# A change to a kernel

A Trainium2 kernel in raw Bass. Each change is traced through the code before it is run; then its result is given, and at the end why.

## The inputs

From the reference program:

~~~python
kernel_name = 'mk_vit_tower_d1_tok_img1024_r4_75a554'
~~~

The reference program's inputs, by name, type and shape:

~~~text
x: float32 [64, 3, 224, 224]
L0_tok_W: float32 [256, 768]
L0_tok_b: float32 [256]
L0_attn_qk: float32 [256, 256]
L0_attn_ov: float32 [256, 256]
L0_ffn_W_r: float32 [256, 256]
L0_ffn_W_k: float32 [256, 256]
L0_ffn_W_v: float32 [256, 256]
L0_ffn_mu_r: float32 [256]
L0_ffn_mu_k: float32 [256]
~~~

## The kernel

This version passes the check below.

~~~python
from contextlib import ExitStack
import concourse.bass as bass
from concourse import mybir
import numpy as np
F32 = mybir.dt.float32
F32R = mybir.dt.float32r
ALU = mybir.AluOpType
ACT = mybir.ActivationFunctionType
AX = mybir.AxisListType
N, CH, IMG, PS, D = 64, 3, 224, 16, 256
G = IMG // PS
T = G * G
TT = T // 2
PAIR = 2 * T
DC = D // 128
PIXELS = CH * PS * PS
PC = PIXELS // 128
PG = PC // 2
STEPS = N // 2
SCALE = 1.0 / 16.0
EPS = 1e-5
MASKED = -(2.0 ** 126)
UNROLL = 2
PEELED = 5
LOOPED = (STEPS - 2 - PEELED) // UNROLL * UNROLL
LAST = 3
class At:
    def __init__(self, off, base=None):
        self.off, self.base = off, base
    def __add__(self, k):
        return At(self.off + k, self.base)
    def times(self, k, c=0):
        return k * self.off + c if self.base is None else self.base * k + (k * self.off + c)
def due(count):
    return not isinstance(count, int) or count > 0
def live(s):
    if s.base is not None:
        return True, True, True, True, True
    k = s.off
    return k + 1 < STEPS, k < STEPS, 1 <= k <= STEPS, 2 <= k <= STEPS + 1, 3 <= k <= STEPS + 2
def block_kernel(nc, x, Wp, b, qk, ov, Wr, Wk, Wv, mu_r, mu_k, pos, out):
    with ExitStack() as ctx:
        def sb(name, shape, dt=F32):
            return ctx.enter_context(nc.sbuf_tensor(name, shape, dt))
        def ps(name):
            return ctx.enter_context(nc.psum_tensor(name, [128, 2, 512], F32))
        def sem(name):
            return ctx.enter_context(nc.semaphore(name))
        ident = sb("ident", [128, 128])
        mask_f = sb("mask_f", [TT, TT])
        ident_r = sb("ident_r", [TT, TT], F32R)
        mask_r = sb("mask_r", [TT, TT], F32R)
        minus_half = sb("minus_half", [TT, 4])
        bias = sb("bias", [128, DC])
        pos_s = sb("pos_s", [128, DC])
        mur = sb("mur", [128, DC])
        muk = sb("muk", [128, DC])
        raw_p = sb("raw_p", [128, PC, D])
        WpH, WpL = sb("WpH", [128, PC, D], F32R), sb("WpL", [128, PC, D], F32R)
        raw = [sb(f"raw_{n}", [128, DC, D]) for n in ("qk", "ov", "Wr", "Wk", "Wv")]
        qkH, qkL = sb("qkH", [128, DC, D], F32R), sb("qkL", [128, DC, D], F32R)
        ovH, ovL = sb("ovH", [128, DC, D], F32R), sb("ovL", [128, DC, D], F32R)
        WrH, WrL = sb("WrH", [128, DC, D], F32R), sb("WrL", [128, DC, D], F32R)
        WkH, WkL = sb("WkH", [128, DC, D], F32R), sb("WkL", [128, DC, D], F32R)
        WvH, WvL = sb("WvH", [128, DC, D], F32R), sb("WvL", [128, DC, D], F32R)
        mix_weights = list(zip(raw, (qkH, ovH, WrH, WkH, WvH), (qkL, ovL, WrL, WkL, WvL)))
        pix = [sb(f"pix{k}", [128, PC, PAIR]) for k in range(2)]
        patH, patL = sb("patH", [128, PC, PAIR], F32R), sb("patL", [128, PC, PAIR], F32R)
        hT = sb("hT", [128, DC, PAIR])
        h = [sb(f"h{k}", [TT, 4, D]) for k in range(2)]
        xn = [sb(f"xn{k}", [TT, 4, D]) for k in range(2)]
        xnTH, xnTL = sb("xnTH", [128, DC, PAIR], F32R), sb("xnTL", [128, DC, PAIR], F32R)
        qH, qL = sb("qH", [128, DC, PAIR], F32R), sb("qL", [128, DC, PAIR], F32R)
        P = sb("P", [TT, 2, 3 * TT])
        PT = sb("PT", [TT, 2, 3 * TT])
        aH, aL = sb("aH", [128, DC, PAIR], F32R), sb("aL", [128, DC, PAIR], F32R)
        h2 = [sb(f"h2_{k}", [TT, 4, D]) for k in range(2)]
        xn2 = sb("xn2", [TT, 4, D])
        x2T = sb("x2T", [128, DC, 2, T + 1])
        dif = sb("dif", [128, DC, PAIR])
        xr, xk = sb("xr", [128, DC, PAIR]), sb("xk", [128, DC, PAIR])
        xrH, xrL = sb("xrH", [128, DC, PAIR], F32R), sb("xrL", [128, DC, PAIR], F32R)
        xkH, xkL = sb("xkH", [128, DC, PAIR], F32R), sb("xkL", [128, DC, PAIR], F32R)
        kk = sb("kk", [128, DC, PAIR])
        kkH, kkL = sb("kkH", [128, DC, PAIR], F32R), sb("kkL", [128, DC, PAIR], F32R)
        gate = sb("gate", [128, DC, PAIR])
        res = [sb(f"res{k}", [TT, 4, D]) for k in range(2)]
        stat = {v: sb(f"stat{v}", [TT, 4, 6]) for v in "XY"}
        mean_gap = {v: sb(f"mean_gap{v}", [TT, 4]) for v in "XY"}
        neg_mean2 = {v: sb(f"neg_mean2{v}", [TT, 4]) for v in "XY"}
        m2_eps = {v: sb(f"m2_eps{v}", [TT, 4]) for v in "XY"}
        var_eps = {v: sb(f"var_eps{v}", [TT, 4]) for v in "XY"}
        neg_mean = {v: sb(f"neg_mean{v}", [TT, 4]) for v in "XY"}
        rstd = {v: sb(f"rstd{v}", [TT, 4]) for v in "XY"}
        shift = {v: sb(f"shift{v}", [TT, 4]) for v in "XY"}
        neg_max = sb("neg_max", [TT, 2, 2])
        exp_bias = sb("exp_bias", [TT, 2, 2])
        row_sum = sb("row_sum", [TT, 2, 2])
        row_inv = sb("row_inv", [TT, 2, 2])
        psX, psW, psY, psZ = ps("psX"), ps("psW"), ps("psY"), ps("psZ")
        s_wp = [sem(f"wp_loaded{g}") for g in range(PG)]
        s_first = [sem(f"first_pair_loaded{g}") for g in range(PG)]
        s_w = [sem(f"weight_loaded{n}") for n in range(5)]
        s_cols = sem("columns_loaded")
        s_z0 = sem("memsets")
        s_const = sem("pool_constants")
        s_round = sem("ident_and_mask_rounded")
        s_zero = sem("x2T_zeroed")
        s_bias = sem("bias_summed")
        s_wph, s_wpl = sem("wp_high"), sem("wp_low")
        s_wh, s_wl = sem("weights_high"), sem("weights_low")
        s_pix = [sem(f"pix_loaded{k}") for k in range(2)]
        s_zh, s_zl = sem("patches_high"), sem("patches_low")
        s_zl_pool = sem("patches_low_by_pool")
        s_zp, s_ze = sem("embed_pe"), sem("embedded")
        s_x1, s_x2, s_x3, s_x4, s_x5, s_x6, s_x7 = (sem(f"x{k}_pe") for k in range(1, 8))
        s_h = sem("h_in_token_layout")
        s_bn = {v: sem(f"bn{v}") for v in "XY"}
        s_parts = {v: sem(f"variance_parts{v}") for v in "XY"}
        s_var = {v: sem(f"var{v}") for v in "XY"}
        s_rstd = {v: sem(f"rstd_done{v}") for v in "XY"}
        s_shift = {v: sem(f"shift_done{v}") for v in "XY"}
        s_norm = {v: sem(f"normed{v}_by_scalar") for v in "XY"}
        s_norm_dve = {v: sem(f"normed{v}_by_vector") for v in "XY"}
        s_x2h, s_x2l = sem("xnT_high"), sem("xnT_low")
        s_x3h, s_x3l = sem("q_high"), sem("q_low")
        s_max, s_ebias, s_exp, s_inv, s_prob = (
            sem("neg_max_done"), sem("exp_bias_done"), sem("exp_done"), sem("inverse_done"), sem("probs"))
        s_pt = sem("probsT")
        s_x6h, s_x6l = sem("attended_high"), sem("attended_low")
        s_h2 = sem("h2_done")
        s_y2, s_y3r, s_y3k, s_y4, s_y5 = (sem(f"y{k}_pe") for k in ("2", "3r", "3k", "4", "5"))
        s_x2T, s_dif = sem("x2T_done"), sem("dif_done")
        s_xr, s_xk = sem("xr_done"), sem("xk_done")
        s_xrh, s_xkh, s_xrl, s_xkl = sem("xr_high"), sem("xk_high"), sem("xr_low"), sem("xk_low")
        s_tanh, s_relu, s_kk, s_kkh, s_kkl = (
            sem("tanh_done"), sem("relu_done"), sem("square_done"), sem("square_high"), sem("square_low"))
        s_gated, s_sum = sem("gated"), sem("result")
        s_out = [sem(f"stored{k}") for k in range(2)]
        block = ctx.enter_context(nc.Block())
        def schedule(eng, prologue, step):
            prologue()
            for s in range(PEELED):
                step(At(s), s)
            with eng.Fori(0, LOOPED, UNROLL) as base:
                for j in range(UNROLL):
                    step(At(PEELED + j, base), PEELED + j)
            for s in range(PEELED + LOOPED, STEPS + LAST):
                step(At(s), s)
        @block.sync
        def _(sp):
            def prologue():
                for g in range(PG):
                    sp.dma_start(pix[0][:, 2 * g:2 * g + 2, :], x[0, :, 2 * g:2 * g + 2, :]).then_inc(s_first[g], 16)
                sp.dma_start(pix[1][:], x[1]).then_inc(s_pix[1], 16)
            def step(s, k):
                Z, X, U, V, W = live(s)
                w = s + -3
                if s.base is not None or s.off + 2 < STEPS:
                    pair = (s + 2).times(1)
                    if s.base is not None:
                        pair = nc.s_assert_within(pair, 0, STEPS - 1, skip_runtime_bounds_check_because=
                                                  "the loop's last step is STEPS - 3")
                    sp.wait_ge(s_zp, s.times(DC, DC))
                    src = x[bass.ds(pair, 1)].rearrange("n p c t -> p (n c) t")
                    sp.dma_start(pix[k % 2][:], src).then_inc(s_pix[k % 2], 16)
                if W:
                    sp.wait_ge(s_sum, w.times(2, 2))
                    dst = out[bass.ds(w.times(1), 1)].rearrange("w t p d -> p (w t) d")
                    sp.dma_start(dst, res[(k - 3) % 2][:]).then_inc(s_out[(k - 3) % 2], 16)
            schedule(sp, prologue, step)
            for k in range(2):
                sp.wait_ge(s_out[k], 16 * (STEPS // 2))
        @block.gpsimd
        def _(pool):
            def prologue():
                pool.memset(ident[:], 0.0).then_inc(s_z0, 1)
                pool.memset(mask_f[:], 0.0).then_inc(s_z0, 1)
                pool.memset(minus_half[:], -0.5).then_inc(s_const, 1)
                pool.wait_ge(s_z0, 2)
                pool.affine_select(out=ident[:], in_=ident[:], compare_op=ALU.not_equal, fill=1.0,
                                   base=0, pattern=[[-1, 128]], channel_multiplier=1).then_inc(s_const, 1)
                pool.affine_select(out=mask_f[:], in_=mask_f[:], compare_op=ALU.is_ge, fill=MASKED,
                                   base=0, pattern=[[-1, TT]], channel_multiplier=1).then_inc(s_const, 1)
                pool.wait_ge(s_const, 3)
            def rstd_of(v, a):
                pool.wait_ge(s_var[v], a.times(1, 1))
                pool.tensor_tensor(rstd[v][:], var_eps[v][:], minus_half[:], ALU.pow).then_inc(s_rstd[v], 1)
                pool.wait_ge(s_rstd[v], a.times(1, 1))
                pool.wait_ge(s_parts[v], a.times(5, 5))
                pool.tensor_tensor(shift[v][:], neg_mean[v][:], rstd[v][:], ALU.mult).then_inc(s_shift[v], 1)
            def low(c, full, high, o):
                return pool.tensor_tensor(o[:, c, :], full[:, c, :], high[:, c, :].bitcast(F32), ALU.subtract)
            def step(s, k):
                Z, X, U, V, W = live(s)
                u, v, w, z = s + -1, s + -2, s + -3, s + 1
                if X:
                    rstd_of("X", s)
                if Z:
                    pool.wait_ge(s_zh, z.times(PG, 2))
                    pool.tensor_tensor(patL[:, 2:4, :], pix[(k + 1) % 2][:, 2:4, :],
                                       patH[:, 2:4, :].bitcast(F32), ALU.subtract).then_inc(s_zl_pool, 1)
                if U:
                    rstd_of("Y", u)
                if V and X:
                    for c in range(DC):
                        pool.wait_ge(s_kkh, v.times(DC, c + 1))
                        low(c, kk, kkH, kkL).then_inc(s_kkl, 1)
                if U and X:
                    for c in range(DC):
                        pool.wait_ge(s_xrh, u.times(DC, c + 1))
                        low(c, xr, xrH, xrL).then_inc(s_xrl, 1)
                if U:
                    for c in range(DC):
                        pool.wait_ge(s_xkh, u.times(DC, c + 1))
                        low(c, xk, xkH, xkL).then_inc(s_xkl, 1)
            schedule(pool, prologue, step)
        @block.scalar
        def _(act):
            def copy(o, i):
                return act.activation(o, i, ACT.Copy)
            def patches_high(k, g):
                return copy(patH[:, 2 * g:2 * g + 2, :], pix[k % 2][:, 2 * g:2 * g + 2, :])
            def tokens(z, m):
                read = z.times(2)
                if due(read):
                    act.wait_ge(s_x1, read)
                act.wait_ge(s_zp, z.times(DC, m + 1))
                act.activation(hT[:, m, :], psZ[:, m, 0:PAIR], ACT.Identity, bias=bias[:, m:m + 1]).then_inc(s_ze, 1)
            def normed(v, a, src, dst):
                act.wait_ge(s_shift[v], a.times(1, 1))
                for t in (0, 1):
                    act.activation(dst[:, t, :], src[:, t, :], ACT.Identity,
                                   bias=shift[v][:, t:t + 1], scale=rstd[v][:, t:t + 1]).then_inc(s_norm[v], 1)
            def highs(a, s_src, src, dst, s_done):
                for c in range(DC):
                    act.wait_ge(s_src, a.times(DC, c + 1))
                    copy(dst[:, c, :], src[:, c, 0:PAIR]).then_inc(s_done, 1)
            def weight_high(n):
                act.wait_ge(s_w[n], 16)
                copy(mix_weights[n][1][:], mix_weights[n][0][:]).then_inc(s_wh, 1)
            def prologue():
                for g in range(PG):
                    act.dma_start(raw_p[:, 2 * g:2 * g + 2, :], Wp[:, 2 * g:2 * g + 2, :]).then_inc(s_wp[g], 16)
                for dst, src in ((pos_s, pos), (bias, b), (mur, mu_r), (muk, mu_k)):
                    act.dma_start(dst[:], src).then_inc(s_cols, 16)
                for n, w in enumerate((qk, ov, Wr, Wk, Wv)):
                    act.dma_start(raw[n][:], w).then_inc(s_w[n], 16)
                for g in range(PG):
                    act.wait_ge(s_wp[g], 16)
                    copy(WpH[:, 2 * g:2 * g + 2, :], raw_p[:, 2 * g:2 * g + 2, :]).then_inc(s_wph, 1)
                    act.wait_ge(s_first[g], 16)
                    patches_high(0, g).then_inc(s_zh, 1)
                weight_high(0)
                act.wait_ge(s_bias, 1)
                for m in range(DC):
                    tokens(At(0), m)
            def step(s, k):
                Z, X, U, V, W = live(s)
                u, v, w, z = s + -1, s + -2, s + -3, s + 1
                def patch_group(g):
                    if Z:
                        if g == 0:
                            act.wait_ge(s_pix[(k + 1) % 2], z.times(8, 8 * ((k + 1) % 2)))
                            act.wait_ge(s_zp, z.times(DC))
                        patches_high(k + 1, g).then_inc(s_zh, 1)
                if U:
                    for i in range(2):
                        act.wait_ge(s_x5, u.times(2, i + 1))
                        copy(PT[:, i, :], psW[0:TT, i, 0:3 * TT]).then_inc(s_pt, 1)
                if X:
                    read = s.times(2, -2)
                    if due(read):
                        act.wait_ge(s_h2, read)
                    for j in range(2):
                        act.wait_ge(s_x1, s.times(2, j + 1))
                        copy(h[k % 2][:, 2 * j:2 * j + 2, :],
                             psX[0:TT, j, :].rearrange("p (t d) -> p t d", t=2)).then_inc(s_h, 1)
                if U:
                    highs(u, s_x6, psW, aH, s_x6h)
                patch_group(0)
                patch_group(1)
                if V:
                    for c in range(DC):
                        act.wait_ge(s_y3r, v.times(DC, c + 1))
                        act.activation(gate[:, c, :], psY[:, c, 0:PAIR], ACT.Tanh, scale=0.5).then_inc(s_tanh, 1)
                patch_group(2)
                if X:
                    normed("X", s, h[k % 2], xn[k % 2])
                if V:
                    for c in range(DC):
                        act.wait_ge(s_y3k, v.times(DC, c + 1))
                        act.activation(kk[:, c, :], psY[:, c, 0:PAIR], ACT.Relu).then_inc(s_relu, 1)
                if X:
                    highs(s, s_x2, psX, xnTH, s_x2h)
                if V:
                    highs(v, s_kk, kk, kkH, s_kkh)
                if U:
                    normed("Y", u, h2[(k - 1) % 2], xn2)
                if Z:
                    tokens(z, 0)
                if X:
                    highs(s, s_x3, psX, qH, s_x3h)
                if k == 0:
                    for n in range(1, 5):
                        weight_high(n)
                if U:
                    mixed = u.times(DC)
                    if due(mixed):
                        act.wait_ge(s_xk, mixed)
                    else:
                        act.wait_ge(s_zero, 1)
                    for c in range(DC):
                        act.wait_ge(s_y2, u.times(DC, c + 1))
                        copy(x2T[:, c, :, 1:T + 1],
                             psY[:, c, 0:PAIR].rearrange("p (i t) -> p i t", i=2)).then_inc(s_x2T, 1)
                    highs(u, s_xr, xr, xrH, s_xrh)
                    highs(u, s_xk, xk, xkH, s_xkh)
                if X:
                    act.wait_ge(s_ebias, s.times(1, 1))
                    for i in range(2):
                        for q in range(2):
                            lo, hi = (0, TT) if q == 0 else (TT, 3 * TT)
                            act.activation(P[:, i, lo:hi], psX[0:TT, i, lo:hi], ACT.Exp,
                                           bias=exp_bias[:, q, i:i + 1], scale=SCALE,
                                           accum_out=row_sum[:, q, i:i + 1]).then_inc(s_exp, 1)
                if Z:
                    tokens(z, 1)
            schedule(act, prologue, step)
        @block.vector
        def _(dve):
            def low(o, full, high):
                return dve.tensor_tensor(o, full, high.bitcast(F32), ALU.subtract)
            def patches_low(k, g):
                two = slice(2 * g, 2 * g + 2)
                return low(patL[:, two, :], pix[k % 2][:, two, :], patH[:, two, :])
            def statistics(v, a, src):
                for t in range(4):
                    if v == "X":
                        dve.wait_ge(s_h, a.times(2, t // 2 + 1))
                    else:
                        dve.wait_ge(s_h2, a.times(2, t // 2 + 1))
                    dve.bn_stats(stat[v][:, t, :], src[:, t, :]).then_inc(s_bn[v], 1)
                mean_e, m2_e, mean_o, m2_o = (stat[v][:, :, j] for j in (1, 2, 4, 5))
                dve.wait_ge(s_bn[v], a.times(4, 4))
                dve.tensor_tensor(mean_gap[v][:], mean_e, mean_o, ALU.subtract).then_inc(s_parts[v], 1)
                dve.scalar_tensor_tensor(neg_mean2[v][:], mean_e, -1.0, mean_o, ALU.mult, ALU.subtract
                                         ).then_inc(s_parts[v], 1)
                dve.scalar_tensor_tensor(m2_eps[v][:], m2_e, D * EPS, m2_o, ALU.add, ALU.add
                                         ).then_inc(s_parts[v], 1)
                dve.wait_ge(s_parts[v], a.times(5, 1))
                dve.scalar_tensor_tensor(mean_gap[v][:], mean_gap[v][:], 0.25, mean_gap[v][:], ALU.mult, ALU.mult
                                         ).then_inc(s_parts[v], 1)
                dve.wait_ge(s_parts[v], a.times(5, 2))
                dve.tensor_scalar_mul(neg_mean[v][:], neg_mean2[v][:], 0.5).then_inc(s_parts[v], 1)
                dve.wait_ge(s_parts[v], a.times(5, 4))
                dve.scalar_tensor_tensor(var_eps[v][:], m2_eps[v][:], 1.0 / D, mean_gap[v][:], ALU.mult, ALU.add
                                         ).then_inc(s_var[v], 1)
            def normed(v, a, src, dst):
                dve.wait_ge(s_shift[v], a.times(1, 1))
                for t in (2, 3):
                    dve.tensor_scalar(dst[:, t, :], src[:, t, :], rstd[v][:, t:t + 1], shift[v][:, t:t + 1],
                                      ALU.mult, ALU.add).then_inc(s_norm_dve[v], 1)
            def lows(a, s_high, src, high, dst, s_done):
                for c in range(DC):
                    dve.wait_ge(s_high, a.times(DC, c + 1))
                    low(dst[:, c, :], src[:, c, 0:PAIR], high[:, c, :]).then_inc(s_done, 1)
            def weight_low(n):
                dve.wait_ge(s_wh, n + 1)
                full, high, lo = mix_weights[n]
                low(lo[:], full[:], high[:]).then_inc(s_wl, 1)
            def prologue():
                dve.memset(x2T[:, :, :, 0:1], 0.0).then_inc(s_zero, 1)
                for g in range(PG):
                    two = slice(2 * g, 2 * g + 2)
                    dve.wait_ge(s_wph, g + 1)
                    low(WpL[:, two, :], raw_p[:, two, :], WpH[:, two, :]).then_inc(s_wpl, 1)
                    dve.wait_ge(s_zh, g + 1)
                    patches_low(0, g).then_inc(s_zl, 1)
                dve.wait_ge(s_cols, 16 * 4)
                dve.tensor_tensor(bias[:], bias[:], pos_s[:], ALU.add).then_inc(s_bias, 1)
                weight_low(0)
                dve.wait_ge(s_const, 3)
                dve.tensor_copy(ident_r[:], ident[0:TT, 0:TT]).then_inc(s_round, 1)
                dve.tensor_copy(mask_r[:], mask_f[:]).then_inc(s_round, 1)
            def step(s, k):
                Z, X, U, V, W = live(s)
                u, v, w, z = s + -1, s + -2, s + -3, s + 1
                def gated():
                    for c in range(DC):
                        dve.wait_ge(s_y4, v.times(DC, c + 1))
                        dve.scalar_tensor_tensor(gate[:, c, :], gate[:, c, :], 1.0, psY[:, c, 0:PAIR],
                                                 ALU.add, ALU.mult).then_inc(s_gated, 1)
                def patch_group(g):
                    if Z:
                        dve.wait_ge(s_zh, z.times(PG, g + 1))
                        patches_low(k + 1, g).then_inc(s_zl, 1)
                if W:
                    stored = w.times(8, -8 * ((k - 3) % 2))
                    if due(stored):
                        dve.wait_ge(s_out[(k - 3) % 2], stored)
                    for j in range(2):
                        two = slice(2 * j, 2 * j + 2)
                        dve.wait_ge(s_y5, w.times(2, j + 1))
                        dve.scalar_tensor_tensor(res[(k - 3) % 2][:, two, :],
                                                 psY[0:TT, j, :].rearrange("p (t d) -> p t d", t=2), 0.5,
                                                 h2[(k - 3) % 2][:, two, :], ALU.mult, ALU.add).then_inc(s_sum, 1)
                if X:
                    statistics("X", s, h[k % 2])
                if U:
                    lows(u, s_x6h, psW, aH, aL, s_x6l)
                patch_group(0)
                patch_group(2)
                if X:
                    normed("X", s, h[k % 2], xn[k % 2])
                if U:
                    read = u.times(2, -2)
                    if due(read):
                        dve.wait_ge(s_sum, read)
                    for j in range(2):
                        dve.wait_ge(s_x7, u.times(2, j + 1))
                        two = slice(2 * j, 2 * j + 2)
                        dve.tensor_tensor(h2[(k - 1) % 2][:, two, :],
                                          psW[0:TT, j, :].rearrange("p (t d) -> p t d", t=2),
                                          h[(k - 1) % 2][:, two, :], ALU.add).then_inc(s_h2, 1)
                    statistics("Y", u, h2[(k - 1) % 2])
                if V:
                    for c in range(DC):
                        dve.wait_ge(s_relu, v.times(DC, c + 1))
                        dve.tensor_tensor(kk[:, c, :], psY[:, c, 0:PAIR], kk[:, c, :], ALU.mult).then_inc(s_kk, 1)
                if V and not X:
                    for c in range(DC):
                        dve.wait_ge(s_kkh, v.times(DC, c + 1))
                        low(kkL[:, c, :], kk[:, c, :], kkH[:, c, :]).then_inc(s_kkl, 1)
                if X:
                    lows(s, s_x2h, psX, xnTH, xnTL, s_x2l)
                if U:
                    normed("Y", u, h2[(k - 1) % 2], xn2)
                if X:
                    lows(s, s_x3h, psX, qH, qL, s_x3l)
                if k == 0:
                    for n in range(1, 5):
                        weight_low(n)
                def mixed(c, mu, o):
                    return dve.scalar_tensor_tensor(o[:, c, :].rearrange("p (i t) -> p i t", i=2),
                                                    dif[:, c, :].rearrange("p (i t) -> p i t", i=2),
                                                    mu[:, c:c + 1], x2T[:, c, :, 0:T], ALU.mult, ALU.add)
                if U:
                    if due(u.times(DC)):
                        dve.wait_ge(s_xk, u.times(DC))
                    for c in range(DC):
                        dve.wait_ge(s_x2T, u.times(DC, c + 1))
                        dve.tensor_tensor(dif[:, c, :].rearrange("p (i t) -> p i t", i=2),
                                          x2T[:, c, :, 1:T + 1], x2T[:, c, :, 0:T], ALU.subtract).then_inc(s_dif, 1)
                    for c in range(DC):
                        dve.wait_ge(s_dif, u.times(DC, c + 1))
                        if due(u.times(DC)):
                            dve.wait_ge(s_xrl, u.times(DC))
                        mixed(c, mur, xr).then_inc(s_xr, 1)
                    for c in range(DC):
                        if due(u.times(DC)):
                            dve.wait_ge(s_xkl, u.times(DC))
                        mixed(c, muk, xk).then_inc(s_xk, 1)
                if U and not X:
                    for c in range(DC):
                        dve.wait_ge(s_xrh, u.times(DC, c + 1))
                        low(xrL[:, c, :], xr[:, c, :], xrH[:, c, :]).then_inc(s_xrl, 1)
                if X:
                    dve.wait_ge(s_x4, s.times(2, 2))
                    for q in range(2):
                        lo, hi = (0, TT) if q == 0 else (TT, 3 * TT)
                        dve.tensor_reduce(neg_max[:, q, :], psX[0:TT, :, lo:hi], axis=AX.X, op=ALU.max,
                                          negate=True).then_inc(s_max, 1)
                    dve.wait_ge(s_max, s.times(2, 2))
                    dve.tensor_scalar_mul(exp_bias[:], neg_max[:], SCALE).then_inc(s_ebias, 1)
                if X:
                    dve.wait_ge(s_exp, s.times(4, 4))
                    dve.reciprocal(row_inv[:], row_sum[:]).then_inc(s_inv, 1)
                    dve.wait_ge(s_inv, s.times(1, 1))
                    for i in range(2):
                        for q in range(2):
                            lo, hi = (0, TT) if q == 0 else (TT, 3 * TT)
                            dve.tensor_scalar_mul(P[:, i, lo:hi], P[:, i, lo:hi],
                                                  row_inv[:, q, i:i + 1]).then_inc(s_prob, 1)
                if V:
                    gated()
            schedule(dve, prologue, step)
        @block.tensor
        def _(pe):
            def three_pass(o, left, right, first=True, last=True):
                (lh, ll), (rh, rl) = left, right
                pe.matmul(o, lh, rh, start=first, stop=False)
                pe.matmul(o, lh, rl, start=False, stop=False)
                return pe.matmul(o, ll, rh, start=False, stop=last)
            def to_d(a, o, weights, data, s_ready, s_done):
                (wh, wl), (dh, dl) = weights, data
                for m in range(DC):
                    e = slice(m * 128, (m + 1) * 128)
                    for c in range(DC):
                        if m == 0:
                            pe.wait_ge(s_ready, a.times(DC, c + 1))
                        mm = three_pass(o[:, m, 0:PAIR], (wh[:, c, e], wl[:, c, e]), (dh[:, c, :], dl[:, c, :]),
                                        c == 0, c == DC - 1)
                    mm.then_inc(s_done, 1)
            def to_tokens(a, o, weights, data, s_ready, s_done):
                (wh, wl), (dh, dl) = weights, data
                for t in range(4):
                    ts = slice(t * TT, (t + 1) * TT)
                    for c in range(DC):
                        if t == 0:
                            pe.wait_ge(s_ready, a.times(DC, c + 1))
                        mm = three_pass(o[0:TT, t // 2, (t % 2) * D:(t % 2 + 1) * D], (dh[:, c, ts], dl[:, c, ts]),
                                        (wh[:, c, :], wl[:, c, :]), c == 0, c == DC - 1)
                    if t % 2 == 1:
                        mm.then_inc(s_done, 1)
            def turned(o, src, s_done):
                for c in range(DC):
                    for t in range(4):
                        mm = pe.transpose(o[:, c, t * TT:(t + 1) * TT], src[:, t, c * 128:(c + 1) * 128],
                                          ident[0:TT, 0:TT])
                    mm.then_inc(s_done, 1)
            def turned_back(o, src, s_done):
                for t in range(4):
                    for c in range(DC):
                        mm = pe.transpose(o[0:TT, t // 2, (t % 2) * D + c * 128:(t % 2) * D + (c + 1) * 128],
                                          src[:, c, t * TT:(t + 1) * TT], ident[:])
                    if t % 2 == 1:
                        mm.then_inc(s_done, 1)
            def embed(z, m, chunks):
                e = slice(m * 128, (m + 1) * 128)
                for c in chunks:
                    if c == 0:
                        left = z.times(DC, m - 1)
                        if due(left):
                            pe.wait_ge(s_ze, left)
                    if m == 0 and c in (0, 4) and due(z.times(1)):
                        pe.wait_ge(s_zl, z.times(2, c // 4 + 2))
                    if m == 0 and c == 2 and due(z.times(1)):
                        pe.wait_ge(s_zl_pool, z.times(1))
                    mm = three_pass(psZ[:, m, 0:PAIR], (WpH[:, c, e], WpL[:, c, e]),
                                    (patH[:, c, :], patL[:, c, :]), c == 0, c == PC - 1)
                    if c == PC - 1:
                        mm.then_inc(s_zp, 1)
            def prologue():
                for g in range(PG):
                    pe.wait_ge(s_wpl, g + 1)
                    pe.wait_ge(s_zl, g + 1)
                    for m in range(DC):
                        embed(At(0), m, (2 * g, 2 * g + 1))
            def step(s, k):
                Z, X, U, V, W = live(s)
                u, v, w, z = s + -1, s + -2, s + -3, s + 1
                if k == 0:
                    pe.wait_ge(s_const, 3)
                if U:
                    if due(u.times(2)):
                        pe.wait_ge(s_h2, u.times(2))
                    for i in range(2):
                        pe.wait_ge(s_prob, u.times(4, 2 * i + 2))
                        for j in range(3):
                            mm = pe.transpose(psW[0:TT, i, j * TT:(j + 1) * TT], P[:, i, j * TT:(j + 1) * TT],
                                              ident[0:TT, 0:TT])
                        mm.then_inc(s_x5, 1)
                if X:
                    pe.wait_ge(s_ze, s.times(DC, DC))
                    if due(s.times(4)):
                        pe.wait_ge(s_exp, s.times(4))
                    turned_back(psX, hT, s_x1)
                if W:
                    pe.wait_ge(s_gated, w.times(DC, DC))
                    turned_back(psY, gate, s_y5)
                if k == 1:
                    pe.wait_ge(s_wl, 5)
                if U:
                    pe.wait_ge(s_pt, u.times(2, 2))
                    values = xn[(k - 1) % 2]
                    for m in range(DC):
                        e = slice(m * 128, (m + 1) * 128)
                        for i in range(2):
                            pe.matmul(psW[:, m, i * T:(i + 1) * T], values[:, 2 * i, e], PT[:, i, 0:T],
                                      start=True, stop=False)
                            mm = pe.matmul(psW[:, m, i * T + TT:(i + 1) * T], values[:, 2 * i + 1, e],
                                           PT[:, i, T:3 * TT], start=False, stop=True)
                        mm.then_inc(s_x6, 1)
                if V:
                    if due(v.times(2)):
                        pe.wait_ge(s_sum, v.times(2))
                    to_d(v, psY, (WrH, WrL), (xrH, xrL), s_xrl, s_y3r)
                if k == 1:
                    embed(z, 0, range(PC))
                if U:
                    to_tokens(u, psW, (ovH, ovL), (aH, aL), s_x6l, s_x7)
                if V:
                    pe.wait_ge(s_tanh, v.times(2, 2))
                    to_d(v, psY, (WkH, WkL), (xkH, xkL), s_xkl, s_y3k)
                if Z and k == 0:
                    embed(z, 0, range(PC))
                if X:
                    pe.wait_ge(s_norm["X"], s.times(2, 2))
                    pe.wait_ge(s_norm_dve["X"], s.times(2, 2))
                    turned(psX, xn[k % 2], s_x2)
                if Z and k > 1:
                    embed(z, 0, range(PC))
                if k == 0:
                    embed(z, 1, (0, 1))
                if X:
                    if k == 0:
                        pe.wait_ge(s_wl, 1)
                    to_d(s, psX, (qkH, qkL), (xnTH, xnTL), s_x2l, s_x3)
                if U:
                    pe.wait_ge(s_norm["Y"], u.times(2, 2))
                    pe.wait_ge(s_norm_dve["Y"], u.times(2, 2))
                    if V:
                        pe.wait_ge(s_kk, v.times(2, 2))
                    turned(psY, xn2, s_y2)
                if Z:
                    embed(z, 1, (2,) if k == 0 else (0, 1))
                if X:
                    if k == 0:
                        pe.wait_ge(s_round, 2)
                    pe.wait_ge(s_x3l, s.times(DC, DC))
                    for i in range(2):
                        for q in range(2):
                            qs = slice(i * T + q * TT, i * T + (q + 1) * TT)
                            ks = slice(i * T, i * T + (q + 1) * TT)
                            o = psX[0:TT, i, (0 if q == 0 else TT):(TT if q == 0 else 3 * TT)]
                            for c in range(DC):
                                three_pass(o, (qH[:, c, qs], qL[:, c, qs]), (xnTH[:, c, ks], xnTL[:, c, ks]),
                                           c == 0, False)
                            mm = pe.matmul(o[:, q * TT:(q + 1) * TT], ident_r[:], mask_r[:], start=False, stop=True)
                        mm.then_inc(s_x4, 1)
                if Z:
                    embed(z, 1, range(3 if k == 0 else 2, PC))
                if V:
                    if U:
                        pe.wait_ge(s_x2T, u.times(DC, DC))
                    to_d(v, psY, (WvH, WvL), (kkH, kkL), s_kkl, s_y4)
            schedule(pe, prologue, step)
def position_columns():
    d = D // 2
    e = np.float32(2.0) * np.arange(d, dtype=np.float32) / np.float32(d)
    w = np.power(10000.0, e.astype(np.float64)).astype(np.float32).astype(np.float64)
    pos = np.stack([np.sin(w), np.cos(w)], axis=1).reshape(-1).astype(np.float32)
    return np.ascontiguousarray(pos.reshape(DC, 128).T)
def patches_of(x):
    p = x.reshape(STEPS, 2, CH, G, PS, G, PS).transpose(0, 2, 4, 6, 1, 3, 5).reshape(STEPS, PC, 128, PAIR)
    return np.ascontiguousarray(p.transpose(0, 2, 1, 3))
def chunked(w):
    return np.ascontiguousarray(w.reshape(-1, 128, w.shape[1]).transpose(1, 0, 2))
_INS = ["x", "L0_tok_W", "L0_tok_b", "L0_attn_qk", "L0_attn_ov", "L0_ffn_W_r", "L0_ffn_W_k", "L0_ffn_W_v",
        "L0_ffn_mu_r", "L0_ffn_mu_k"]
def kernel(**inputs):
    import concourse.bacc as bacc
    from concourse.bass_utils import run_bass_kernel_spmd
    nc = bacc.Bacc("TRN2", target_bir_lowering=False, num_devices=1)
    arrays = {f"in_{name}": np.asarray(inputs[name]) for name in _INS}
    arrays["in_x"] = patches_of(arrays["in_x"])
    w = arrays["in_L0_tok_W"].reshape(D, PS, PS, CH).transpose(3, 1, 2, 0).reshape(PIXELS, D)
    arrays["in_L0_tok_W"] = chunked(w)
    for name in ("L0_attn_qk", "L0_attn_ov"):
        arrays[f"in_{name}"] = chunked(arrays[f"in_{name}"])
    for name in ("L0_ffn_W_r", "L0_ffn_W_k", "L0_ffn_W_v"):
        arrays[f"in_{name}"] = chunked(arrays[f"in_{name}"].T)
    for name in ("L0_tok_b", "L0_ffn_mu_r", "L0_ffn_mu_k"):
        arrays[f"in_{name}"] = np.ascontiguousarray(arrays[f"in_{name}"].reshape(DC, 128).T)
    arrays["in_pos"] = position_columns()
    args = [nc.dram_tensor(n, a.shape, mybir.dt.from_np(a.dtype), kind="ExternalInput").ap()
            for n, a in arrays.items()]
    args.append(nc.dram_tensor("out", (STEPS, 4, TT, D), F32, kind="ExternalOutput").ap())
    block_kernel(nc, *args)
    r = run_bass_kernel_spmd(nc, [arrays], core_ids=[0])
    return r.results[0]["out"].reshape(N, T, D)
~~~

## The check

Each version is built for the chip and then run in the instruction-level simulator with its race detector on. The run must end, and the outputs must be finite and agree with the reference within bounds. A version can fail by a data race, a semaphore race, a deadlock, NaN or inf, wrong values, a read of memory that it has not written, or a refusal by the build. The simulator fills memory that was never written with NaN and refuses most reads of bytes that still belong to an earlier tile.

## Change 1, to the kernel above

~~~diff
--- before.py
+++ after.py
@@ -23,6 +23,7 @@
 UNROLL = 2
 PEELED = 5
 LOOPED = (STEPS - 2 - PEELED) // UNROLL * UNROLL
+WARM_UP = 40
 LAST = 3
 class At:
     def __init__(self, off, base=None):
@@ -38,6 +39,8 @@
         return True, True, True, True, True
     k = s.off
     return k + 1 < STEPS, k < STEPS, 1 <= k <= STEPS, 2 <= k <= STEPS + 1, 3 <= k <= STEPS + 2
+def mixes(X, xr, xk):
+    return (xr, xk) if X else (xk, xr)
 def block_kernel(nc, x, Wp, b, qk, ov, Wr, Wk, Wv, mu_r, mu_k, pos, out):
     with ExitStack() as ctx:
         def sb(name, shape, dt=F32):
@@ -47,9 +50,9 @@
         def sem(name):
             return ctx.enter_context(nc.semaphore(name))
         ident = sb("ident", [128, 128])
-        mask_f = sb("mask_f", [TT, TT])
+        mask_f = sb("mask_f", [TT, 2, TT])
         ident_r = sb("ident_r", [TT, TT], F32R)
-        mask_r = sb("mask_r", [TT, TT], F32R)
+        mask_r = sb("mask_r", [TT, 2, TT], F32R)
         minus_half = sb("minus_half", [TT, 4])
         bias = sb("bias", [128, DC])
         pos_s = sb("pos_s", [128, DC])
@@ -152,6 +155,7 @@
             def prologue():
                 for g in range(PG):
                     sp.dma_start(pix[0][:, 2 * g:2 * g + 2, :], x[0, :, 2 * g:2 * g + 2, :]).then_inc(s_first[g], 16)
+                sp.wait_ge(s_first[PG - 1], 16)
                 sp.dma_start(pix[1][:], x[1]).then_inc(s_pix[1], 16)
             def step(s, k):
                 Z, X, U, V, W = live(s)
@@ -181,8 +185,13 @@
                 pool.affine_select(out=ident[:], in_=ident[:], compare_op=ALU.not_equal, fill=1.0,
                                    base=0, pattern=[[-1, 128]], channel_multiplier=1).then_inc(s_const, 1)
                 pool.affine_select(out=mask_f[:], in_=mask_f[:], compare_op=ALU.is_ge, fill=MASKED,
-                                   base=0, pattern=[[-1, TT]], channel_multiplier=1).then_inc(s_const, 1)
+                                   base=0, pattern=[[0, 2], [-1, TT]], channel_multiplier=1).then_inc(s_const, 1)
                 pool.wait_ge(s_const, 3)
+                patches_low(At(0), 0)
+            def patches_low(z, k):
+                pool.wait_ge(s_zh, z.times(PG, 2))
+                pool.tensor_tensor(patL[:, 2:4, :], pix[k % 2][:, 2:4, :], patH[:, 2:4, :].bitcast(F32),
+                                   ALU.subtract).then_inc(s_zl_pool, 1)
             def rstd_of(v, a):
                 pool.wait_ge(s_var[v], a.times(1, 1))
                 pool.tensor_tensor(rstd[v][:], var_eps[v][:], minus_half[:], ALU.pow).then_inc(s_rstd[v], 1)
@@ -197,20 +206,18 @@
                 if X:
                     rstd_of("X", s)
                 if Z:
-                    pool.wait_ge(s_zh, z.times(PG, 2))
-                    pool.tensor_tensor(patL[:, 2:4, :], pix[(k + 1) % 2][:, 2:4, :],
-                                       patH[:, 2:4, :].bitcast(F32), ALU.subtract).then_inc(s_zl_pool, 1)
+                    patches_low(z, k + 1)
                 if U:
                     rstd_of("Y", u)
                 if V and X:
                     for c in range(DC):
                         pool.wait_ge(s_kkh, v.times(DC, c + 1))
                         low(c, kk, kkH, kkL).then_inc(s_kkl, 1)
-                if U and X:
+                if U:
                     for c in range(DC):
                         pool.wait_ge(s_xrh, u.times(DC, c + 1))
                         low(c, xr, xrH, xrL).then_inc(s_xrl, 1)
-                if U:
+                if U and X:
                     for c in range(DC):
                         pool.wait_ge(s_xkh, u.times(DC, c + 1))
                         low(c, xk, xkH, xkL).then_inc(s_xkl, 1)
@@ -244,17 +251,20 @@
                     act.dma_start(raw_p[:, 2 * g:2 * g + 2, :], Wp[:, 2 * g:2 * g + 2, :]).then_inc(s_wp[g], 16)
                 for dst, src in ((pos_s, pos), (bias, b), (mur, mu_r), (muk, mu_k)):
                     act.dma_start(dst[:], src).then_inc(s_cols, 16)
-                for n, w in enumerate((qk, ov, Wr, Wk, Wv)):
-                    act.dma_start(raw[n][:], w).then_inc(s_w[n], 16)
+                act.wait_ge(s_const, 3)
+                copy(ident_r[:], ident[0:TT, 0:TT]).then_inc(s_round, 1)
+                copy(mask_r[:], mask_f[:]).then_inc(s_round, 1)
                 for g in range(PG):
                     act.wait_ge(s_wp[g], 16)
                     copy(WpH[:, 2 * g:2 * g + 2, :], raw_p[:, 2 * g:2 * g + 2, :]).then_inc(s_wph, 1)
                     act.wait_ge(s_first[g], 16)
                     patches_high(0, g).then_inc(s_zh, 1)
-                weight_high(0)
+                for n, w in enumerate((qk, ov, Wr, Wk, Wv)):
+                    act.dma_start(raw[n][:], w).then_inc(s_w[n], 16)
                 act.wait_ge(s_bias, 1)
                 for m in range(DC):
                     tokens(At(0), m)
+                weight_high(0)
             def step(s, k):
                 Z, X, U, V, W = live(s)
                 u, v, w, z = s + -1, s + -2, s + -3, s + 1
@@ -280,10 +290,12 @@
                     highs(u, s_x6, psW, aH, s_x6h)
                 patch_group(0)
                 patch_group(1)
-                if V:
+                def tanh(bank):
                     for c in range(DC):
                         act.wait_ge(s_y3r, v.times(DC, c + 1))
-                        act.activation(gate[:, c, :], psY[:, c, 0:PAIR], ACT.Tanh, scale=0.5).then_inc(s_tanh, 1)
+                        act.activation(gate[:, c, :], bank[:, c, 0:PAIR], ACT.Tanh, scale=0.5).then_inc(s_tanh, 1)
+                if V and k != STEPS + 1:
+                    tanh(psY)
                 patch_group(2)
                 if X:
                     normed("X", s, h[k % 2], xn[k % 2])
@@ -295,6 +307,8 @@
                     highs(s, s_x2, psX, xnTH, s_x2h)
                 if V:
                     highs(v, s_kk, kk, kkH, s_kkh)
+                if k == STEPS + 1:
+                    tanh(psW)
                 if U:
                     normed("Y", u, h2[(k - 1) % 2], xn2)
                 if Z:
@@ -314,8 +328,8 @@
                         act.wait_ge(s_y2, u.times(DC, c + 1))
                         copy(x2T[:, c, :, 1:T + 1],
                              psY[:, c, 0:PAIR].rearrange("p (i t) -> p i t", i=2)).then_inc(s_x2T, 1)
-                    highs(u, s_xr, xr, xrH, s_xrh)
-                    highs(u, s_xk, xk, xkH, s_xkh)
+                    for mix in mixes(X, (s_xr, xr, xrH, s_xrh), (s_xk, xk, xkH, s_xkh)):
+                        highs(u, *mix)
                 if X:
                     act.wait_ge(s_ebias, s.times(1, 1))
                     for i in range(2):
@@ -375,19 +389,19 @@
                     two = slice(2 * g, 2 * g + 2)
                     dve.wait_ge(s_wph, g + 1)
                     low(WpL[:, two, :], raw_p[:, two, :], WpH[:, two, :]).then_inc(s_wpl, 1)
-                    dve.wait_ge(s_zh, g + 1)
-                    patches_low(0, g).then_inc(s_zl, 1)
+                    if g != 1:
+                        dve.wait_ge(s_zh, g + 1)
+                        patches_low(0, g).then_inc(s_zl, 1)
                 dve.wait_ge(s_cols, 16 * 4)
                 dve.tensor_tensor(bias[:], bias[:], pos_s[:], ALU.add).then_inc(s_bias, 1)
                 weight_low(0)
-                dve.wait_ge(s_const, 3)
-                dve.tensor_copy(ident_r[:], ident[0:TT, 0:TT]).then_inc(s_round, 1)
-                dve.tensor_copy(mask_r[:], mask_f[:]).then_inc(s_round, 1)
             def step(s, k):
                 Z, X, U, V, W = live(s)
                 u, v, w, z = s + -1, s + -2, s + -3, s + 1
                 def gated():
                     for c in range(DC):
+                        if k == STEPS + 1:
+                            dve.wait_ge(s_tanh, v.times(DC, c + 1))
                         dve.wait_ge(s_y4, v.times(DC, c + 1))
                         dve.scalar_tensor_tensor(gate[:, c, :], gate[:, c, :], 1.0, psY[:, c, 0:PAIR],
                                                  ALU.add, ALU.mult).then_inc(s_gated, 1)
@@ -452,19 +466,17 @@
                         dve.wait_ge(s_x2T, u.times(DC, c + 1))
                         dve.tensor_tensor(dif[:, c, :].rearrange("p (i t) -> p i t", i=2),
                                           x2T[:, c, :, 1:T + 1], x2T[:, c, :, 0:T], ALU.subtract).then_inc(s_dif, 1)
-                    for c in range(DC):
-                        dve.wait_ge(s_dif, u.times(DC, c + 1))
-                        if due(u.times(DC)):
-                            dve.wait_ge(s_xrl, u.times(DC))
-                        mixed(c, mur, xr).then_inc(s_xr, 1)
-                    for c in range(DC):
-                        if due(u.times(DC)):
-                            dve.wait_ge(s_xkl, u.times(DC))
-                        mixed(c, muk, xk).then_inc(s_xk, 1)
+                    if due(u.times(DC)):
+                        dve.wait_ge(s_xrl, u.times(DC))
+                        dve.wait_ge(s_xkl, u.times(DC))
+                    for mu, o, s_done in mixes(X, (mur, xr, s_xr), (muk, xk, s_xk)):
+                        for c in range(DC):
+                            dve.wait_ge(s_dif, u.times(DC, c + 1))
+                            mixed(c, mu, o).then_inc(s_done, 1)
                 if U and not X:
                     for c in range(DC):
-                        dve.wait_ge(s_xrh, u.times(DC, c + 1))
-                        low(xrL[:, c, :], xr[:, c, :], xrH[:, c, :]).then_inc(s_xrl, 1)
+                        dve.wait_ge(s_xkh, u.times(DC, c + 1))
+                        low(xkL[:, c, :], xk[:, c, :], xkH[:, c, :]).then_inc(s_xkl, 1)
                 if X:
                     dve.wait_ge(s_x4, s.times(2, 2))
                     for q in range(2):
@@ -533,25 +545,25 @@
                         left = z.times(DC, m - 1)
                         if due(left):
                             pe.wait_ge(s_ze, left)
-                    if m == 0 and c in (0, 4) and due(z.times(1)):
-                        pe.wait_ge(s_zl, z.times(2, c // 4 + 2))
-                    if m == 0 and c == 2 and due(z.times(1)):
-                        pe.wait_ge(s_zl_pool, z.times(1))
+                    if m == 0 and c in (0, 4):
+                        pe.wait_ge(s_zl, z.times(2, c // 4 + 1))
+                    if m == 0 and c == 2:
+                        pe.wait_ge(s_zl_pool, z.times(1, 1))
                     mm = three_pass(psZ[:, m, 0:PAIR], (WpH[:, c, e], WpL[:, c, e]),
                                     (patH[:, c, :], patL[:, c, :]), c == 0, c == PC - 1)
                     if c == PC - 1:
                         mm.then_inc(s_zp, 1)
             def prologue():
+                pe.wait_ge(s_const, 3)
+                for n in range(WARM_UP):
+                    pe.transpose(psX[:, 0, 0:128], ident[:], ident[:])
                 for g in range(PG):
                     pe.wait_ge(s_wpl, g + 1)
-                    pe.wait_ge(s_zl, g + 1)
                     for m in range(DC):
                         embed(At(0), m, (2 * g, 2 * g + 1))
             def step(s, k):
                 Z, X, U, V, W = live(s)
                 u, v, w, z = s + -1, s + -2, s + -3, s + 1
-                if k == 0:
-                    pe.wait_ge(s_const, 3)
                 if U:
                     if due(u.times(2)):
                         pe.wait_ge(s_h2, u.times(2))
@@ -582,7 +594,7 @@
                             mm = pe.matmul(psW[:, m, i * T + TT:(i + 1) * T], values[:, 2 * i + 1, e],
                                            PT[:, i, T:3 * TT], start=False, stop=True)
                         mm.then_inc(s_x6, 1)
-                if V:
+                if V and k != STEPS + 1:
                     if due(v.times(2)):
                         pe.wait_ge(s_sum, v.times(2))
                     to_d(v, psY, (WrH, WrL), (xrH, xrL), s_xrl, s_y3r)
@@ -591,8 +603,14 @@
                 if U:
                     to_tokens(u, psW, (ovH, ovL), (aH, aL), s_x6l, s_x7)
                 if V:
-                    pe.wait_ge(s_tanh, v.times(2, 2))
+                    if k != STEPS + 1:
+                        pe.wait_ge(s_tanh, v.times(2, 2))
+                    else:
+                        pe.wait_ge(s_sum, v.times(2))
                     to_d(v, psY, (WkH, WkL), (xkH, xkL), s_xkl, s_y3k)
+                if k == STEPS + 1:
+                    pe.wait_ge(s_h2, 2 * STEPS)
+                    to_d(v, psW, (WrH, WrL), (xrH, xrL), s_xrl, s_y3r)
                 if Z and k == 0:
                     embed(z, 0, range(PC))
                 if X:
@@ -626,9 +644,9 @@
                             o = psX[0:TT, i, (0 if q == 0 else TT):(TT if q == 0 else 3 * TT)]
                             for c in range(DC):
                                 three_pass(o, (qH[:, c, qs], qL[:, c, qs]), (xnTH[:, c, ks], xnTL[:, c, ks]),
-                                           c == 0, False)
-                            mm = pe.matmul(o[:, q * TT:(q + 1) * TT], ident_r[:], mask_r[:], start=False, stop=True)
-                        mm.then_inc(s_x4, 1)
+                                           q == 0 and c == 0, False)
+                        last_keys = psX[0:TT, i, 0:4 * TT].rearrange("p (q t) -> p q t", q=2)[:, :, 0:TT]
+                        pe.matmul(last_keys, ident_r[:], mask_r[:], start=False, stop=True).then_inc(s_x4, 1)
                 if Z:
                     embed(z, 1, range(3 if k == 0 else 2, PC))
                 if V:
~~~

### Trace

1. Hunks in order.
 - `WARM_UP` and `mixes` are added.
 - `mask_f`/`mask_r` grow to `[TT, 2, TT]`.
 - SP waits `s_first[2]` before loading `pix[1]`.
 - Pool's mask pattern gains a zero step. Its `patches_low` also runs in the prologue. It now lows `xr` whenever U holds and `xk` only under `U and X`.
 - Act rounds the identity and mask (`s_round`), issues the raw weight DMAs later and runs `weight_high(0)` after `tokens`. At k = 33, tanh moves later and reads `psW`. `highs` for xr/xk follow `mixes`.
 - DVE skips prologue group 1, loses the rounding, gains an `s_tanh` wait at k = 33, reorders the mixes and lows `xk` at k = 32.
 - PE gets new `s_zl`/`s_zl_pool` counts, warm-up transposes into `psX`, y3r on `psW` at k = 33, and one mask matmul per image with a single start.

2. Constants: STEPS = 32, TT = 98, T = 196, PAIR = 392, DC = 2, PC = 6, PG = 3, LOOPED = 24. Steps 0–4 are peeled, 5–28 looped, 29–34 form the tail. At k = 32 U, V, W hold; at k = 33 only V, W; at k = 34 only W. `k == STEPS + 1` can hold only in the tail, since loop bodies carry k = 5 or 6.

3. Patch counts. DVE's prologue makes 2 increments of `s_zl` (g = 0, 2), then 2 per step. `z.times(2, c // 4 + 1)` gives 1 and 2 at z = 0, 3 and 4 at z = 1, 63 and 64 at z = 31: correct. Pool makes 1 increment in the prologue and 1 per step; `z.times(1, 1)` gives 1, 2, …, 32: correct. PE's dropped prologue wait is replaced by the waits in `embed` for m = 0 at c = 0, 2, 4; m = 1 follows them in PE order.

4. Who writes `patL[:, 2:4]` at z = 0? Pool, after `s_zh >= 2`, which Act raises after `patches_high(0, 1)`. Could a later write overtake PE? At z = 1 Pool needs `s_zh >= 5`, and Act raises that only after `s_zp >= 2`. SP's refill of `pix[0]` also waits `s_zp >= 2`; PE got there past `s_zl_pool >= 1`, so Pool had read `pix[0]`.

5. Startup cycles? Pool raises `s_const` to 3 before its new wait on `s_zh`. Act waits `s_const`, rounds, then makes the highs. DVE's lows and bias need only Act's highs and the column DMAs. PE embeds, Act's `tokens` get `s_zp`, then `weight_high(0)` releases DVE's `weight_low(0)`. The raw DMAs were issued before that. SP's extra wait is met by its own loads. No edge points backwards.

6. Warm-up. `ident` is complete at `s_const >= 3`, and that wait now stands ahead of every PE use. The 40 transposes write `psX[:, 0, 0:128]`; nobody reads `psX` before `s_x1`. The Trainium skill's tensor-engine page says matmuls start and complete in program order, so `turned_back` lands after them. The same range is overwritten before Act reads it.

7. Mask values. Pattern `[[0, 2], [-1, 98]]` with channel multiplier 1 yields p − t in both copies, so each half equals the old mask. Act's Copy writes F32R from SBUF, as its other highs do, and PE waits `s_round >= 2`. The memset covers both halves before the select through `s_z0`.

8. Mask placement. `psX[0:98, i, 0:392]` split into two runs of 196 and cut to 98 gives columns 0–97 and 196–293. The old q = 0 mask was at 0–97; the old q = 1 mask was at 98 + 98 = 196–293. Output and moving operand are both 98×2×98, 196 columns in one bank.

9. Does q = 1 without start add to stale x3 data? The PSUM page of the Trainium skill says a first matmul clears the bits of its whole bank over the written quadrants. M = 98 spans all four quadrants. The q = 0 start clears columns 98–293 as well, q = 0 sets bits only on columns 0–97, so q = 1's first pass overwrites and the rest add. The mask then adds where bits are set. `s_x4` still rises once per image, after all its scores.

10. Mix order. For X steps it stays xr then xk, only with both low waits earlier: DVE needs `s_xrl` and `s_xkl >= 2u`, produced by Pool in the preceding step from Act's preceding highs. At k = 32, DVE makes xk, then xr, then waits `s_xkh`; Act highs xk, then xr; Pool waits `s_xrh`. All three agree, no cycle.

11. Two engines now raise `s_xkl`. Pool's last is 62 at k = 31. DVE waits `s_xkl >= 62` before its mixes at k = 32, so its increments 63 and 64 come after. PE's k = 32 waits are 61 and 62. `s_xrl` now belongs to Pool alone.

12. Can `xkL` be overwritten under PE's y3k of v = 30? PE issues y3k before `turned(psY, xn2, s_y2)`; the chain `s_y2` → `s_x2T` → `s_dif` → `s_xk` → `s_xkh` precedes DVE's write. The same chain covers `xkH` and `xrH`. The early `s_xk` at k = 32 frees `x2T` before xr has read it, but no U step remains to write it.

13. k = 33, v = 31. PE runs y5 for w = 30, waits `s_sum >= 62` (DVE's w = 30 result), and writes y3k into `psY`. It then waits `s_h2 >= 64`, the total over u = 0..31, and writes y3r into `psW`. Every earlier reader of `psW` fed x7 or finished by that DVE add, so the banks are free.

14. Act at 33: Relu, kk highs, then tanh on `psW` after `s_y3r` 63, 64. DVE: square, kk lows, then `gated` with `s_tanh` 63, 64 and `s_y4`. PE's y4 waits `s_kkl`, which follows both readers of each `psY` bank. No wait depends on its own result. `gate` is rewritten only after y5 read it, since y3r follows y5 on PE.

15. Space: per-partition tensors sum to about 190,952 bytes, with 784 added, under the skill's roughly 208 KiB usable.

16. Weighing: the riskiest new access is y3r into `psW` at k = 33 with the tanh no longer ahead of y4. `pe.wait_ge(s_h2, 2 * STEPS)` and DVE's `s_tanh` wait close it. No fault was found; the forecast is a pass.

Verdict before the run: it passes the check (chance of passing: 90 in 100).

### Result

The version passed the check.

## Why change 1 passed

A near version failed with a data race:

~~~text
RaceCondition: Single-core race (core 0)
READ(gate) without proper synchronization with prior op WRITE(gate) which is Activation instruction #1141, but this READ is only synchronized with Activation instructions through #1140.
Prior Instruction I-1167 : ACT Activation wait:S[y3r_pe]>=63 out=[dt.float32@gate_set:[[784, 128], [1, 392]]] in=[dt.float32@psW_set:[[1024, 128], [1, 392]], 0, 0.5, 0] func=ActivationFunctionType.Tanh  update:S[tanh_done]++1
[cut]
~~~

From that version to this one:

~~~diff
--- before.py
+++ after.py
@@ -401,4 +401,6 @@
                 def gated():
                     for c in range(DC):
+                        if k == STEPS + 1:
+                            dve.wait_ge(s_tanh, v.times(DC, c + 1))
                         dve.wait_ge(s_y4, v.times(DC, c + 1))
                         dve.scalar_tensor_tensor(gate[:, c, :], gate[:, c, :], 1.0, psY[:, c, 0:PAIR],
~~~

The most fragile place is the last V step, k = 33. Before the change, PE executed `pe.wait_ge(s_tanh, v.times(2, 2))` ahead of y3k and hence ahead of y4, so DVE's `s_y4` wait also covered the tanh that writes `gate`. At k = 33 PE now waits on `s_sum` there, and `tanh(psW)` moves behind the `kk` highs. The y4 chain (`s_kkh`, `s_kkl`, `s_y4`) then proves only those Act copies complete.

The near version lacks `dve.wait_ge(s_tanh, v.times(DC, c + 1))` in `gated()`. Its message names the Tanh waiting `y3r_pe` >= 63 and reading `psW`, Activation instruction #1141, while the read of `gate` is ordered only through #1140, likely the last `kkH` copy. With the added wait, `gated()` needs `s_tanh` 63 and 64 before it reads the two chunks.

The rule is from the message: a read must be synchronized with the write it follows. `psW` itself is freed by `pe.wait_ge(s_h2, 2 * STEPS)`, which is 64. The old contents of `gate` are safe because y5 reads them before y3r in PE order.

On a chip. No chip run of this version is shown, and a pass in the simulator leaves that open.

The trace in hindsight. The forecast was right, and steps 14 and 16 decided it: they name DVE's `s_tanh` waits at 63 and 64 as needed once tanh is no longer ahead of y4, which is what the near version's race confirms. The recounts agree: `s_zl` 63 and 64 at z = 31, `s_xkl` 62 from Pool, mask columns 0–97 and 196–293, and 190,952 bytes with 784 added. The pass settles, for the simulator, the doubts over the single start per image, the warm-up transposes and the two engines that raise `s_xkl`.

To carry over. When a change moves a producer behind a different wait in one step, check each consumer that was ordered only through the removed wait, and confirm that it now waits on that producer's semaphore with the right count, or on another semaphore whose wait also covers that producer.
